# A change to a kernel

A Trainium2 kernel in raw Bass. Each change is traced through the code before it is run; then its result is given, and at the end why.

## The inputs

From the reference program:

~~~python
kernel_name = 'mk_audio_tower_d2_tok_audfeat512_r4_b7d00c'
~~~

The reference program's inputs, by name, type and shape:

~~~text
x: float32 [64, 256, 23]
L0_tok_W: float32 [128, 115]
L0_tok_b: float32 [128]
L0_tok_gamma: float32 [128]
L0_tok_beta: float32 [128]
L0_attn_W_proj: float32 [128, 128, 4]
L0_attn_W_filt: float32 [128, 128, 3]
L0_ffn_Wg: float32 [128, 8]
L0_ffn_W1: float32 [8, 128, 256]
L0_ffn_b1: float32 [8, 256]
L0_ffn_W2: float32 [8, 256, 128]
L0_ffn_b2: float32 [8, 128]
L1_attn_wq: float32 [128, 128]
L1_attn_bq: float32 [128]
L1_attn_wk: float32 [128, 128]
L1_attn_bk: float32 [128]
L1_attn_wv: float32 [128, 128]
L1_attn_bv: float32 [128]
L1_attn_wg: float32 [128, 128]
L1_attn_bg: float32 [128]
L1_ffn_Wg: float32 [128, 8]
L1_ffn_bg: float32 [8]
L1_ffn_W1: float32 [8, 128, 512]
L1_ffn_b1: float32 [8, 512]
L1_ffn_W2: float32 [8, 512, 128]
L1_ffn_b2: float32 [8, 128]
~~~

## The kernel

This version passes the check below. Parts that the changes do not touch are left out, as marked.

~~~python
from contextlib import ExitStack
import concourse.bass as bass
from concourse import mybir
FP32 = mybir.dt.float32
BF16 = mybir.dt.bfloat16
I32 = mybir.dt.int32
ALU = mybir.AluOpType
ACT = mybir.ActivationFunctionType
AX = mybir.AxisListType
B, T_IN, D_IN = 64, 256, 23
CTX = 5
L = T_IN - CTX + 1
HALF = L // 2
NT = 2 * B
TOK = B * L
F = 128
QT = 4
QN = QT * HALF
QF = QT * F
NQ = NT // QT
PATCH = CTX * D_IN
EPS = 1e-5
STAGES = 3
PAD = 3 * HALF
E = 8
TOPK = L * 2 // E
F0 = 256
F1 = 512
HEADS = 8
HD = F // HEADS
# ... lines 31 to 34 left out
RB = 256
# ... lines 36 to 44 left out
    def __init__(self, eng, sem, at=0, per=0, base=0):
        self.eng, self.sem, self.n, self.start = eng, sem, 0, at * per + base
# ... lines 47 to 51 left out
    def link(self, ins):
        self.sig(ins)
        self.wait()
class Tools:
    def __init__(self, nc, top):
        self.nc, self.top = nc, top
    def sem(self, name):
        return self.top.enter_context(self.nc.semaphore(name))
    def sb(self, ctx, name, shape, dt=FP32):
        return ctx.enter_context(self.nc.sbuf_tensor(name, list(shape), dt))
    def ps(self, ctx, name, dt=FP32):
        return ctx.enter_context(self.nc.psum_tensor(name, [128, 2048 // (4 if dt == FP32 else 2)], dt))
def tdnn(nc, k, d, ident, small, bn, fm, filt_dram):
    ctx = ExitStack()
    with ctx:
# ... lines 67 to 73 left out
        nhalf = k.sb(ctx, "nhalf", [F, 1])
# ... lines 75 to 80 left out
        consts = k.sem("consts")
# ... lines 82 to 96 left out
        def _(sp):
# ... lines 98 to 103 left out
            with sp.Fori(0, NQ // U) as i:
                for u in range(U):
                    sp.wait_ge(win_copied, i * U + u + 1)
                    for b in range(2):
                        at = d["x"][bass.ds((i * U + u) * (2 * T_IN * D_IN) + b * T_IN * D_IN, 1)]
                        src = bass.AP(at.tensor, at.offset, [[D_IN, HALF], [HALF * D_IN, 2], [1, PATCH]])
# ... lines 110 to 133 left out
        def _(act):
# ... lines 135 to 140 left out
            with act.Fori(0, NQ // U) as i:
# ... lines 142 to 144 left out
                for u in range(U):
                    act.wait_ge(y_done, i * U + u + 1)
                    apart(act)
                    act.activation(fm[:, bass.ds((i * U + u) * QN, QN)], p_y[u][:, 0:QN], ACT.Relu).then_inc(relu_done, 1)
        @block.gpsimd
        def _(pool):
            pool.memset(nhalf[:, :], -0.5).then_inc(nhalf_set, 1)
            pool.memset(filt[:, 0, :, 0:HALF], 0.0).then_inc(nhalf_set, 1)
            pool.memset(filt[:, 1, :, L:PAD], 0.0).then_inc(filt_zero, 1)
            pool.wait_ge(nhalf_set, 2)
            pool.wait_ge(bn_step, 2)
            pool.tensor_tensor(out=rs[:, 1:2], in0=rs[:, 0:1], in1=nhalf[:, :], op=ALU.pow).then_inc(rstd_done, 1)
        @block.vector
        def _(dve):
            for u in range(U):
                dve.memset(patch[:, u, :, PATCH:PATCH + 1], 1.0).then_inc(ones_set, 1)
            with dve.Fori(0, NQ) as i:
                dve.wait_ge(relu_done, i + 1 + U)
                dve.bn_stats(stats[:, bass.ds(i * 6, 6)], fm[:, bass.ds(i * QN, QN)]).then_inc(ones_set, 1)
# ... lines 164 to 167 left out
            dve.wait_ge(consts, 80)
# ... lines 169 to 172 left out
def first_norm(nc, k, d, ident, bn, fm, fm_rev, h0_dram):
    ctx = ExitStack()
    with ctx:
# ... lines 176 to 183 left out
        nhalf = k.sb(ctx, "nhalf_b", [HALF, QT])
# ... lines 185 to 195 left out
        xt_done = k.sem("xt_done")
# ... lines 197 to 200 left out
        def _(sp):
            with sp.Fori(0, NQ // U) as i:
                for u in range(U):
                    sp.wait_ge(ht_copied, i * U + u + 1 + U)
                    sp.dma_start(h0_dram[:, bass.ds((i * U + u) * QF, QF)], ht[:, u, :]).then_inc(h0_out[u], 16)
# ... lines 206 to 208 left out
        def _(pe):
            with pe.Fori(0, NQ // U) as i:
# ... lines 211 to 216 left out
                for u in range(U):
# ... lines 218 to 222 left out
                    m.then_inc(xt_done, 1)
        @block.scalar
        def _(act):
# ... lines 226 to 228 left out
            with act.Fori(0, NQ // U) as i:
                for u in range(U):
                    act.activation(hn[:, u, :], fm[:, bass.ds((i * U + u) * QN, QN)], ACT.Identity,
                                   bias=bn[:, 1:2], scale=bn[:, 0:1]).then_inc(hn_ready, 1)
# ... lines 233 to 236 left out
                for u in range(U):
                    act.wait_ge(xt_done, i * U + u + 1)
                    apart(act)
                    act.activation(fm[:, bass.ds((i * U + u) * QN, QN)], p_x[u][:, 0:QN], ACT.Copy).then_inc(fm_copied, 1)
        @block.gpsimd
        def _(pool):
            ch = Chain(pool, pool_step)
            ch.link(pool.memset(nhalf[:, :], -0.5))
            with pool.Fori(0, NQ // U) as i:
                for u in range(U):
# ... lines 247 to 250 left out
                    pool.tensor_tensor(out=lrs[:, u, :], in0=lve[:, u, :], in1=nhalf[:, :], op=ALU.pow).then_inc(rstd_done, 1)
        @block.vector
        def _(dve):
            dve.sem_inc(rev_copied, U)
            with dve.Fori(0, NQ // U) as i:
# ... lines 256 to 271 left out
                for u in range(U):
                    dve.wait_ge(fm_copied, i * U + u + 1)
                    rev = fm_rev[:, bass.ds((i * U + u) * QN, QN)].rearrange("p (j t) -> p j t", j=QT)
                    src = p_x[u][:, 0:QN].rearrange("p (j t) -> p j t", j=QT)[:, :, ::-1]
                    dve.tensor_copy(rev, src).then_inc(rev_copied, 1)
def convolutions(nc, k, d, fm, fm_rev, filt_dram, att_dram):
    ctx = ExitStack()
    with ctx:
# ... lines 280 to 284 left out
        NB = 8
# ... lines 286 to 305 left out
        def _(sp):
            sp.dma_start(w_proj[:, :, :, :], d["w_proj"]).then_inc(w_in, 16)
            with sp.Fori(0, NG) as g:
                for m in range(TILES):
                    s, c = m // (2 * NS), (m % (2 * NS)) * 2
                    kind, first = ((1, 0), (0, 1), (1, 0))[s]
                    at = filt_dram.ap().rearrange("r s c t -> (r s c t)")[
                        bass.ds(g * (CG * PAD) + ((kind * STAGES + s) * F + c) * PAD + first, 1)]
                    src = bass.AP(at.tensor, at.offset, [[1, HALF], [PAD, 2], [1, L]])
                    sp.wait_ge(conv_done, g * TILES + m + 1)
                    sp.dma_start(toep[:, m % TR, :, :], src).then_inc(toep_in[m % TR], 16)
        @block.tensor
        def _(pe):
            pe.wait_ge(w_in, 16)
            with pe.Fori(0, NG) as g:
                for n, (o, bg, half) in enumerate(banks()):
                    pe.wait_ge(proj_copied, g * BANKS + n + 1)
                    src = fm_rev if o else fm
# ... lines 324 to 349 left out
        def _(act):
            act.sem_inc(proj_copied, 4)
            with act.Fori(0, NG) as g:
                for n, (o, bg, half) in enumerate(banks()):
# ... lines 354 to 359 left out
                    src = p_p[n % 4][0:HALF, :].rearrange("t (b k) -> t k b", b=NB)
                    act.activation(dst, src, ACT.Copy).then_inc(proj_copied, 1)
# ... lines 362 to 371 left out
        def _(dve):
            dve.sem_inc(conv_done, TR)
            dve.sem_inc(prod_done, 4)
            with dve.Fori(0, NG) as g:
                for n in range(STEPS):
# ... lines 377 to 381 left out
                    if s < STAGES - 1:
                        dve.tensor_tensor(nxt, y, nxt, ALU.mult).then_inc(prod_done, 1)
# ... lines 384 to 389 left out
def attach_norm(nc, k, d, ident, h0_dram, att_dram, h, xf, s_tok):
    ctx = ExitStack()
    with ctx:
# ... lines 393 to 403 left out
        nhalf = k.sb(ctx, "nhalf_d", [HALF, QT])
        p_f = [k.ps(ctx, f"p_f{r}") for r in range(2)]
        p_x = [k.ps(ctx, f"p_xd{u}") for u in range(U)]
        p_l = [k.ps(ctx, f"p_l{r}") for r in range(2)]
        consts = k.sem("consts_d")
# ... lines 409 to 416 left out
        xt_done = k.sem("xt_done_d")
# ... lines 418 to 423 left out
        def _(sp):
            sp.dma_start(flip[:, :], d["flip"]).then_inc(consts, 16)
            sp.dma_start(wg0[:, :], d["wg0"]).then_inc(consts, 16)
            with sp.Fori(0, NQ // U) as i:
                for u in range(U):
                    sp.wait_ge(joined, i * U + u + 1)
                    sp.dma_start(h0[:, u, :], h0_dram[:, bass.ds((i * U + u) * QF, QF)]).then_inc(quad_in[u], 16)
# ... lines 431 to 434 left out
        def _(pe):
            pe.wait_ge(consts, 32)
            with pe.Fori(0, NQ // U) as i:
                for u in range(U):
# ... lines 439 to 441 left out
                    for j in range(QT):
                        b, half = j // 2, j % 2
# ... lines 444 to 446 left out
                for u in range(U):
# ... lines 448 to 453 left out
                    m.then_inc(xt_done, 1)
# ... lines 455 to 463 left out
        def _(act):
            act.sem_inc(xt_copied, U)
            with act.Fori(0, NQ // U) as i:
                for u in range(U):
# ... lines 468 to 470 left out
                    act.wait_ge(xt_done, n + 1)
                    act.activation(xt[:, u, :], p_x[u][:, 0:QN], ACT.Copy).then_inc(xt_copied, 1)
        @block.gpsimd
        def _(pool):
# ... lines 475 to 477 left out
            with pool.Fori(0, NQ // U) as i:
                pc = Chain(pool, pool_step, i, U, 1)
                for u in range(U):
# ... lines 481 to 483 left out
                    pool.tensor_tensor(out=lrs[:, u, :], in0=lve[:, u, :], in1=nhalf[:, :], op=ALU.pow).then_inc(rstd_done, 1)
                for u in range(U):
# ... lines 486 to 488 left out
                    pool.tensor_copy(xf[:, bass.ds(n * QN, QN)], xt[:, u, :]).then_inc(xf_copied, 1)
        @block.vector
        def _(dve):
            dve.sem_inc(joined, U)
            dve.sem_inc(log_copied, U)
            with dve.Fori(0, NQ // U) as i:
                ch = Chain(dve, dve_step, i, U)
                for u in range(U):
# ... lines 497 to 499 left out
                    dve.tensor_tensor(h[:, bass.ds(n * QF, QF)], p_f[u % 2][0:HALF, :], h0[:, u, :], ALU.add).then_inc(joined, 1)
# ... lines 501 to 517 left out
                for u in range(U):
# ... lines 519 to 521 left out
                    src = p_l[u % 2][0:HALF, 0:QT * E].rearrange("t (b h e) -> t h b e", b=2, h=2)
                    dve.tensor_copy(s_tok[:, :, bass.ds(n * 2, 2), :], src).then_inc(log_copied, 1)
def choose(nc, k, d, ident, h, s_tok, g_tok):
    ctx = ExitStack()
    with ctx:
        BG = 16
        NBG = B // BG
# ... lines 529 to 535 left out
        gate = k.sb(ctx, "gate", [128, NBG, L])
        ones = k.sb(ctx, "ones_e", [128, L])
# ... lines 538 to 540 left out
        p_s = [k.ps(ctx, f"p_s{r}") for r in range(2)]
        p_g = [k.ps(ctx, f"p_g{r}") for r in range(2)]
        p_b = [k.ps(ctx, f"p_b{r}") for r in range(4)]
# ... lines 544 to 546 left out
        probs = k.sem("probs")
# ... lines 548 to 570 left out
        def _(pe):
            pe.wait_ge(probs, 1)
# ... lines 573 to 587 left out
            for n in range(2 * NBG * 4):
                g, half, sub = n // 8, n // 4 % 2, n % 4
# ... lines 590 to 594 left out
        def _(dve):
            ch = Chain(dve, dve_step)
            ch.link(dve.tensor_reduce(mx[:, :], s_flat, AX.X, ALU.max))
            dve.tensor_tensor(s_flat, s_flat, mx[:, :].unsqueeze(2).to_broadcast([HALF, NT, E]), ALU.subtract).then_inc(shifted, 1)
# ... lines 599 to 601 left out
            dve.tensor_tensor(s_flat, s_flat, mx[:, :].unsqueeze(2).to_broadcast([HALF, NT, E]), ALU.mult).then_inc(probs, 1)
# ... lines 603 to 615 left out
            at = TOPK - 1 - 8 * (rounds - 1)
# ... lines 617 to 629 left out
            dve.tensor_tensor(gate[:, :, :], above[:, :, :], st[:, :, :], ALU.mult).then_inc(gates, NBG)
            for half in range(2):
                dve.wait_ge(g_t, half + 1)
                dve.tensor_copy(g_tok[:, half, :, :].rearrange("t b e -> t (b e)"), p_g[half][0:HALF, :])
            for n in range(2 * NBG * 4):
                g, half, sub = n // 8, n // 4 % 2, n % 4
                tiles = h[:, :].rearrange("t (b h f) -> t h b f", h=2, f=F)[:, half, g * BG + sub * 4:g * BG + sub * 4 + 4, :]
                dve.wait_ge(b2_done, n + 1)
                dve.tensor_tensor(tiles, p_b[n % 4][0:HALF, :].rearrange("t (b f) -> t b f", b=4), tiles, ALU.add).then_inc(b2_added, 1)
            dve.wait_ge(b2_added, 2 * NBG * 4)
def mixture0(nc, k, d, h, xf, g_tok):
    ctx = ExitStack()
    with ctx:
# ... lines 643 to 685 left out
        def _(act):
            act.sem_inc(gelu_done, 4)
            act.wait_ge(w_in, 48)
            with act.Fori(0, NQ) as i:
                for e in range(E):
                    n = i * E + e
                    act.wait_ge(w2_done, n + 1)
                    for c in range(CH):
                        act.wait_ge(w1_done, n * 2 + c + 1)
                        act.activation(hid[:, e % 4, c, :], p_1[e % 2][c][:, 0:QN], ACT.Gelu,
                                       bias=b1[:, e, c:c + 1]).then_inc(gelu_done, 1)
        @block.vector
        def _(dve):
            dve.sem_inc(w2_done, 4)
            dve.sem_inc(acc_done, 4)
            with dve.Fori(0, NQ) as i:
# ... lines 702 to 705 left out
                for e in range(E):
# ... lines 707 to 710 left out
                    for j in range(QT):
                        at = bass.ds(i * QF + j * F, F)
                        a = acc[:, j * F:(j + 1) * F]
                        m = dve.scalar_tensor_tensor(h[:, at] if e == E - 1 else a, p_2[e % 4][0:HALF, j * F:(j + 1) * F],
                                                     gq[:, j % 2, j // 2, e:e + 1], h[:, at] if e == 0 else a,
                                                     ALU.mult, ALU.add)
                    m.then_inc(acc_done, 1)
# ... lines 718 to 735 stand in the diff
                    k.sb(ctx, "lve_" + name, [HALF, 2, QT]), k.sb(ctx, "lrs_" + name, [HALF, 2, QT]))
        prep_norm = norm_buffers("p")
# ... lines 738 to 749 stand in the diff
        xrt = k.sb(ctx, "xrt", [F, QN])
        xs = k.sb(ctx, "xs", [HALF, 2, QF])
        lg = k.sb(ctx, "lg", [HALF, QT, E])
# ... lines 753 to 759 left out
        p_b = k.ps(ctx, "p_bq")
        p_s = [k.ps(ctx, f"p_sc{r}") for r in range(2)]
        p_o = [k.ps(ctx, f"p_o{u}") for u in range(2)]
        p_r = k.ps(ctx, "p_r")
# ... lines 764 to 769 stand in the diff
        pool_route = k.sem("pool_route")
        var_p = k.sem("var_p")
        var_r = k.sem("var_r")
        rstd_p = k.sem("rstd_p")
        rstd_r = k.sem("rstd_r")
        xn_ready = k.sem("xn_ready_g")
        xt_done = k.sem("xt_done_g")
        xt_copied = k.sem("xt_copied_g")
        q_done = k.sem("q_done")
        q_copied = k.sem("q_copied")
        k_done = k.sem("k_done")
        k_copied = k.sem("k_copied")
        vg_done = k.sem("vg_done")
        v_added = k.sem("v_added")
        silu_done = k.sem("silu_done")
        s_done = k.sem("s_done")
        decayed = k.sem("decayed")
        av_done = k.sem("av_done")
        h3_done = k.sem("h3_done")
        h3_out = [k.sem(f"h3_out{u}") for u in range(2)]
        xr_ready = k.sem("xr_ready")
        xr_done = k.sem("xr_done")
        xr_copied = k.sem("xr_copied")
        lg_done = k.sem("lg_done")
# ... lines 794 to 796 left out
        pre_done = k.sem("pre_done")
        idx_done = k.sem("idx_done")
# ... lines 799 to 811 stand in the diff
                sp.wait_ge(h3_done, q + 1 + 2)
                dst = h3_dram[bass.ds(q * QN, QN), :].rearrange("(j t) f -> t j f", j=QT)
# ... lines 814 to 817 left out
            for u in range(2):
                sp.wait_ge(h3_out[u], 16 * (NQ // 2 + 1))
# ... lines 820 to 826 stand in the diff
                for j in range(QT):
                    m = pe.transpose(p_a[:, j * HALF:(j + 1) * HALF], xn[:, u, j * F:(j + 1) * F], ident[0:HALF, 0:HALF])
                m.then_inc(xt_done, 1)
            def prep_q(q, u):
                pe.wait_ge(xt_copied, q + 1)
                pe.matmul(p_b[:, 0:QN], wq[:, :], xt[:, u, :], start=True, stop=True).then_inc(q_done, 1)
# ... lines 833 to 839 stand in the diff
                    for half in range(2):
                        j = 2 * b + half
                        m = pe.matmul((p_b, p_a)[b][0:HALF, half * 2 * F:(half + 1) * 2 * F],
                                      xt[:, u, j * HALF:(j + 1) * HALF], wvg[:, :], start=True, stop=True)
# ... lines 844 to 872 stand in the diff
                for j in range(QT):
                    m = pe.transpose(p_r[:, j * HALF:(j + 1) * HALF], xr[:, u, j * F:(j + 1) * F], ident[0:HALF, 0:HALF])
                m.then_inc(xr_done, 1)
            def route_logits(q):
# ... lines 877 to 889 stand in the diff
                        m = pe.matmul(to, ones[:, :], hot[:, i, :], start=(j == QT and i == 0), stop=(i == j - 1))
                m.then_inc(pre_done, 1)
            def quad(q, u, prep, route):
                for n in range(NH):
                    scores(q, u, n)
# ... lines 895 to 916 stand in the diff
            prep_v(0, 0)
            quad(0, 0, True, False)
# ... lines 919 to 926 left out
            route_places(NQ - 1)
        @block.scalar
        def _(act):
# ... lines 930 to 951 stand in the diff
                act.activation(xrt[:, :], p_r[:, 0:QN], ACT.Copy).then_inc(xr_copied, 1)
            def route_exp(q):
                act.wait_ge(z_ready, q + 1)
                act.activation(ez[:, :, :], lg[:, :, :], ACT.Exp).then_inc(ez_done, 1)
# ... lines 956 to 971 stand in the diff
            with act.Fori(1, NQ // 2 - 1) as t:
                quad(t * 2, 0, True, True)
                quad(t * 2 + 1, 1, True, True)
            quad(NQ - 2, 0, True, True)
            quad(NQ - 1, 1, False, True)
            route_x(NQ - 1)
# ... lines 978 to 985 stand in the diff
                apart(pool)
                ch = Chain(pool, step, q, 1)
                ch.link(pool.tensor_scalar(lve[:, u, :], lmv[:, u, :, 1], EPS, None, ALU.add))
                pool.tensor_tensor(out=lrs[:, u, :], in0=lve[:, u, :], in1=nhalf[:, :], op=ALU.pow).then_inc(done, 1)
            def send(q, u, t):
                if not (isinstance(q, int) and q == 0):
                    pool.wait_ge(sent[1 - u], (t + u) * 64)
                    pool.sem_inc(xs_free, 1)
                pool.wait_ge(idx_done, q + 2)
                apart(pool)
                for j in range(QT):
# ... lines 997 to 1006 stand in the diff
            quad(0, 0, 0, True, False)
            quad(1, 1, 0, True, True)
# ... lines 1009 to 1013 left out
            rstd(NQ - 1, 1, var_r, route_norm, pool_route, rstd_r)
            send(NQ - 1, 1, NQ // 2 - 1)
            for u in range(2):
# ... lines 1017 to 1028 stand in the diff
                lst, lmv, _, _ = bufs
                for j in range(QT):
                    m = dve.bn_stats(lst[:, u, j, :], src(j))
# ... lines 1032 to 1036 left out
            def normed(u, bufs, src, to):
                _, lmv, _, lrs = bufs
                for j in range(QT):
                    m = dve.tensor_scalar(to[:, u, j * F:(j + 1) * F], src(j), lmv[:, u, j, 0:1], lrs[:, u, j:j + 1],
                                          ALU.subtract, ALU.mult)
                return m
            def prep_stats(q, u):
                stats(Chain(dve, prep_step, q, 1), u, prep_norm, lambda j: h[:, bass.ds(q * QF + j * F, F)], var_p)
            def prep_xn(q, u):
                dve.wait_ge(xt_done, q + 1)
                dve.wait_ge(rstd_p, q + 1)
                apart(dve)
# ... lines 1049 to 1070 stand in the diff
                dve.wait_ge(xr_done, q + 1)
                dve.wait_ge(rstd_r, q + 1)
                normed(u, route_norm, lambda j: h3[:, u, j * F:(j + 1) * F], xr).then_inc(xr_ready, 1)
            def over_e(r):
                return r4[:, r, :].unsqueeze(2).to_broadcast([HALF, QT, E])
            def over_j(c):
# ... lines 1077 to 1083 stand in the diff
                dve.wait_ge(ez_done, q + 1)
                dve.tensor_reduce(r4[:, 1, :], ez[:, :, :], AX.X, ALU.add)
                ch.link(dve.tensor_reduce(r4[:, 2, :], ez[:, :, :], AX.X, ALU.max))
                dve.reciprocal(r4[:, 3, :], r4[:, 1, :])
                ch.link(dve.tensor_tensor(eq[:, :, :], ez[:, :, :], over_e(2), ALU.is_equal))
                dve.tensor_tensor(r4[:, 4, :], r4[:, 2, :], r4[:, 3, :], ALU.mult)
# ... lines 1090 to 1101 stand in the diff
                ch.link(dve.tensor_reduce(r4[:, 0, :], pz[:, :, :], AX.X, ALU.add))
                dve.tensor_copy(idx[:, u, :], r4[:, 0, :]).then_inc(idx_done, 1)
            ROUTE_LINKS = 11
# ... lines 1105 to 1125 stand in the diff
            prep_stats(0, 0)
            prep_xn(0, 0)
            prep_vg(0, 0)
# ... lines 1129 to 1131 left out
                quad(t * 2, 0, t, True, True)
                quad(t * 2 + 1, 1, t, True, True)
            quad(NQ - 2, 0, NQ // 2 - 1, True, True)
# ... lines 1135 to 1143 stand in the diff
    with ctx:
        zeros = k.sb(ctx, "zeros", [128, RB // 128 * F])
# ... lines 1146 to 1152 left out
        consts = k.sem("consts_h")
# ... lines 1154 to 1159 left out
        def _(pool):
            pool.memset(zeros[:, :], 0.0).then_inc(zero_set, 1)
        def rows(ap):
            return ap.rearrange("(p r) f -> p (r f)", p=128)
        @block.sync
        def _(sp):
            sp.dma_start(kk[:, :, :], d["kk"]).then_inc(consts, 16)
            sp.dma_start(v[:, 8, :], d["region"]).then_inc(consts, 16)
            sp.dma_start(v[:, 9, :], d["number"]).then_inc(consts, 16)
            sp.wait_ge(zero_set, 1)
            sp.dma_start(rows(h3_dram[TOK:TOK + RB, :]), zeros[:, :]).then_inc(zero_out, 16)
            sp.dma_start(rows(xs_dram[DUMMY_IN:DUMMY_IN + RB, :]), zeros[:, :]).then_inc(zero_out, 16)
            sp.wait_ge(ends_ready, 1)
            for e in range(E):
                row = sp.value_load(vi[0:1, 0, e:e + 1], min_val=e * REG, max_val=e * REG + TOK)
                sp.dma_start(rows(xs_dram[bass.ds(row, RB), :]), zeros[:, :]).then_inc(zero_out, 16)
            sp.wait_ge(zero_out, 16 * (E + 2))
        @block.vector
        def _(dve):
            ch = Chain(dve, step)
            count, tiles, off, first, ones, last, region, number = (v[:, r, :] for r in (0, 1, 2, 3, 4, 5, 8, 9))
            ch.link(dve.memset(ones, 1.0))
            dve.wait_ge(consts, 48)
# ... lines 1183 to 1208 left out
def mixture1(nc, k, d, ident, tab, xs_dram, h3_dram, out):
    ctx = ExitStack()
    with ctx:
# ... lines 1212 to 1291 left out
        def _(pe):
# ... lines 1293 to 1299 left out
            def first(t, u):
# ... lines 1301 to 1337 left out
        def _(act):
# ... lines 1339 to 1342 left out
            with act.Fori(0, NK // 2) as i:
                for u in range(2):
                    t = i * 2 + u
                    act.wait_ge(y_done, t + 1)
                    for c in range(CH):
                        if c % 2 == 0:
                            act.wait_ge(up_done, t * 2 + c // 2 + 1 + 4)
                        m = act.activation(hid[:, u, c, :], p_u[u][c // 2][:, c % 2 * RB:(c % 2 + 1) * RB], ACT.Relu,
                                           bias=b1e[:, u, c:c + 1])
# ... lines 1352 to 1354 left out
        def _(dve):
# ... lines 1356 to 1362 left out
            def result(t, r4, turn):
# ... lines 1364 to 1373 left out
                dve.tensor_tensor(res[:, r4, :, :], y[:, u, :, :], h3[:, r4, :, :], ALU.add).then_inc(res_done, 1)
# ... lines 1375 to 1388 left out
def audio_tower(nc, d, out):
    top = ExitStack()
    with top:
# ... lines 1392 to 1394 left out
        filt_dram = nc.dram_tensor("filt_dram", [2, STAGES, F, PAD], FP32)
        ident = k.sb(top, "ident", [128, 128])
        small = k.sb(top, "small", [128, 8])
# ... lines 1398 to 1418 left out
        retain_and_route(nc, k, d, ident, small, h, base, xs_dram, h3_dram)
        plan_tiles(nc, k, d, base, tab, xs_dram, h3_dram)
        mixture1(nc, k, d, ident, tab, xs_dram, h3_dram, out)
def constants():
    import numpy as np
    half = F // 2
    freqs = np.float32(10000.0) ** (-np.arange(half, dtype=np.float32) / np.float32(half))
# ... lines 1426 to 1436 stand in the diff
            "number": np.arange(E, dtype=np.float32)[None, :],
            "kk": np.repeat(np.arange(NK, dtype=np.float32), E).reshape(1, NK, E)}
    return {**more, "ident": np.eye(128, dtype=np.float32), "flip": np.eye(HALF, dtype=np.float32)[::-1].copy(), "pe_t": np.ascontiguousarray(pe.T)}
def kernel(**inputs):
    import numpy as np
    import concourse.bacc as bacc
    from concourse.bass_utils import run_bass_kernel_spmd
    a = {n: np.asarray(v) for n, v in inputs.items()}
    rows = constants()
    rows["x"] = a["x"].reshape(-1)
    rows["tok_w"] = np.concatenate([a["L0_tok_W"].T, a["L0_tok_b"][None, :]], axis=0)
    even = rows.pop("even")
    rows["small"] = np.stack([a["L0_tok_gamma"], a["L0_tok_beta"], even, (even == 0).astype(np.float32), a["L1_attn_bq"],
# ... lines 1450 to 1467 left out
    rows = {n: np.ascontiguousarray(v) for n, v in rows.items()}
# ... lines 1469 to 1475 left out
~~~

## The check

Each version is built for the chip and then run in the instruction-level simulator with its race detector on. The run must end, and the outputs must be finite and agree with the reference within bounds. A version can fail by a data race, a semaphore race, a deadlock, NaN or inf, wrong values, a read of memory that it has not written, or a refusal by the build. The simulator fills memory that was never written with NaN and refuses most reads of bytes that still belong to an earlier tile. The race detector takes semaphore waits and drains, with what follows from them, as order. Queue order serves between TensorE's matmuls and transposes, except in the row-tile case below; on another engine it does not order a compute instruction's write after an earlier compute instruction's read, whatever the distance. It also counts as data races, when nothing orders them, two engines on one PSUM bank and 32-partition quadrant, reads included; two matmuls from different row tiles of one tiling mode into one bank and quadrant; and two Pool instructions in which different Q7 cores both read or both write the same 16 partitions, the cores being counted from each operand's start partition. A wait on an engine's compute instruction covers its earlier compute instructions. Most reads of SBUF or PSUM bytes last written under another tensor's name are refused, padding included.

## Change 1, to the kernel above

~~~diff
--- before.py
+++ after.py
@@ -718,18 +718,21 @@
 def retain_and_route(nc, k, d, ident, small, h, base, xs_dram, h3_dram):
     ctx = ExitStack()
     with ctx:
-        W = 3 * HALF
+        HG = 4
+        STEP = [(b, jt, it, g) for b in range(2) for jt, it in ((0, 0), (1, 0), (1, 1)) for g in range(HEADS // HG)]
+        NH = len(STEP)
+        WL = 96
         wq = k.sb(ctx, "wq", [F, F])
         wk = k.sb(ctx, "wk", [F, F])
         wvg = k.sb(ctx, "wvg", [F, 2 * F])
         bvg = k.sb(ctx, "bvg", [HALF, 2 * F])
-        wg1 = k.sb(ctx, "wg1", [F, E])
+        wg1 = k.sb(ctx, "wg1", [F, WL])
         bg1 = k.sb(ctx, "bg1", [HALF, E])
         prio = k.sb(ctx, "prio", [HALF, E])
         before_f = k.sb(ctx, "before_f", [HALF, HALF])
         before = k.sb(ctx, "before", [HALF, HALF], BF16)
         ones = k.sb(ctx, "ones_g", [HALF, HALF], BF16)
-        decay = k.sb(ctx, "decay", [HALF, HEADS, W])
+        decay = k.sb(ctx, "decay", [HALF, 2, HEADS, HALF])
         nhalf = k.sb(ctx, "nhalf_g", [HALF, QT])
         def norm_buffers(name):
             return (k.sb(ctx, "lst_" + name, [HALF, 2, QT, 6]), k.sb(ctx, "lmv_" + name, [HALF, 2, QT, 2]),
@@ -738,12 +741,12 @@
         route_norm = norm_buffers("r")
         xn = k.sb(ctx, "xn_g", [HALF, 2, QF])
         xt = k.sb(ctx, "xt_g", [F, 2, QN])
-        q_even = k.sb(ctx, "q_even", [F, 2, QN])
-        q_odd = k.sb(ctx, "q_odd", [F, 2, QN])
+        qm = k.sb(ctx, "qm", [F, 2, HEADS, QN])
         kt = k.sb(ctx, "kt", [F, 2, QN])
-        vg = k.sb(ctx, "vg", [HALF, 2, QT, 2 * F])
+        vp = k.sb(ctx, "vp", [HALF, 2, QT, HEADS, F])
+        gate = k.sb(ctx, "gate_g", [HALF, QF])
         silu = k.sb(ctx, "silu", [HALF, 2, QF])
-        probs = k.sb(ctx, "probs_g", [HALF, 4, W])
+        probs = k.sb(ctx, "probs_g", [HALF, 4, QN])
         gated = k.sb(ctx, "gated", [HALF, QF])
         h3 = k.sb(ctx, "h3", [HALF, 2, QF])
         xr = k.sb(ctx, "xr", [HALF, 2, QF])
@@ -764,6 +767,7 @@
         p_l = k.ps(ctx, "p_lr")
         consts = k.sem("consts_g")
         set_up = k.sem("set_up")
+        wg1_cleared = k.sem("wg1_cleared")
         prep_step = k.sem("prep_step")
         route_step = k.sem("route_step")
         pool_prep = k.sem("pool_prep")
@@ -799,13 +803,13 @@
         sent = [k.sem(f"sent{u}") for u in range(2)]
         xs_free = k.sem("xs_free")
         block = ctx.enter_context(nc.Block())
-        NH = 2 * HEADS
-        HEAD = [2 * (n % 4) + n // 4 % 2 for n in range(NH)]
         @block.sync
         def _(sp):
-            for name, to in (("wq", wq), ("wk", wk), ("wvg", wvg), ("wg1", wg1), ("before", before_f)):
+            for name, to in (("wq", wq), ("wk", wk), ("wvg", wvg), ("before", before_f)):
                 sp.dma_start(to[:, :], d[name]).then_inc(consts, 16)
-            sp.dma_start(decay[:, :, :], d["decay"]).then_inc(consts, 16)
+            sp.dma_start(decay[:, :, :, :], d["decay"]).then_inc(consts, 16)
+            sp.wait_ge(wg1_cleared, 1)
+            sp.dma_start(wg1[:, 0:E], d["wg1"]).then_inc(consts, 16)
             for name, to, n in (("bvg", bvg, 2 * F), ("bg1", bg1, E), ("prio", prio, E), ("region", base, E)):
                 sp.dma_start(to[:, :], bass.AP(d[name].tensor, 0, [[0, HALF], [1, n]])).then_inc(consts, 16)
             def store(q, u):
@@ -820,7 +824,7 @@
         @block.tensor
         def _(pe):
             pe.wait_ge(consts, 160)
-            pe.wait_ge(set_up, 3)
+            pe.wait_ge(set_up, 5)
             def prep_x(q, u):
                 pe.wait_ge(xn_ready, q + 1)
                 pe.wait_ge(v_added, q * 2 + 2)
@@ -833,7 +837,7 @@
             def prep_k(q, u):
                 pe.matmul(p_a[:, 0:QN], wk[:, :], xt[:, u, :], start=True, stop=True).then_inc(k_done, 1)
             def prep_v(q, u):
-                pe.wait_ge(q_copied, q * 2 + 2)
+                pe.wait_ge(q_copied, q + 1)
                 for b in range(2):
                     if b:
                         pe.wait_ge(k_copied, q + 1)
@@ -844,29 +848,27 @@
                     m.then_inc(vg_done, 1)
             def scores(q, u, n):
                 if n == 0:
-                    pe.wait_ge(q_copied, q * 2 + 2)
+                    pe.wait_ge(q_copied, q + 1)
                     pe.wait_ge(k_copied, q + 1)
                 pe.wait_ge(decayed, q * NH + n + 1)
-                b, head = n // HEADS, HEAD[n]
-                rows = slice(head // 2 * 32, head // 2 * 32 + 32)
-                qq = (q_even, q_odd)[head % 2]
-                at = b * L
-                pe.matmul(p_s[n % 2][0:HALF, 0:HALF], kt[rows, u, at:at + HALF], qq[rows, u, at:at + HALF],
-                          start=True, stop=True)
-                pe.matmul(p_s[n % 2][0:HALF, HALF:W], kt[rows, u, at + HALF:at + L], qq[rows, u, at:at + L],
+                b, jt, it, g = STEP[n]
+                pe.matmul(p_s[n % 2][0:HALF, 0:QN], kt[:, u, (2 * b + jt) * HALF:(2 * b + jt + 1) * HALF],
+                          qm[:, u, g * HG:(g + 1) * HG, (2 * b + it) * HALF:(2 * b + it + 1) * HALF],
                           start=True, stop=True).then_inc(s_done, 1)
             def values(q, u, n):
                 if n == 0:
                     pe.wait_ge(h3_done, q + 1)
                     pe.wait_ge(v_added, q * 2 + 2 + 2)
                 pe.wait_ge(decayed, q * NH + n + 1 + 2)
-                b, head = n // HEADS, HEAD[n]
-                pr = probs[:, n % 4, :]
-                hd = slice(head * HD, (head + 1) * HD)
-                to = [p_o[u][0:HALF, (2 * b + half) * F + head * HD:(2 * b + half) * F + (head + 1) * HD] for half in range(2)]
-                pe.matmul(to[0], pr[:, 0:HALF], vg[:, u, 2 * b, hd], start=True, stop=False)
-                pe.matmul(to[0], pr[:, HALF:2 * HALF], vg[:, u, 2 * b + 1, hd], start=False, stop=True)
-                pe.matmul(to[1], pr[:, 2 * HALF:W], vg[:, u, 2 * b + 1, hd], start=True, stop=True).then_inc(av_done, 1)
+                b, jt, it, g = STEP[n]
+                first, last = jt == it and g == 0, jt == 1 and g == HEADS // HG - 1
+                flat = vp[:, u, 2 * b + jt, :, :].rearrange("t h x -> t (h x)")
+                for c in range(HG):
+                    head = g * HG + c
+                    at = head * (F - HD)
+                    m = pe.matmul(p_o[u][0:HALF, (2 * b + it) * F:(2 * b + it + 1) * F], probs[:, n % 4, c * HALF:(c + 1) * HALF],
+                                  flat[:, at:at + F], start=(first and c == 0), stop=(last and c == HG - 1))
+                m.then_inc(av_done, 1)
             def route_x(q, u):
                 pe.wait_ge(xr_ready, q + 1)
                 pe.wait_ge(xr_copied, q + 1)
@@ -877,13 +879,13 @@
                 pe.wait_ge(xr_copied, q + 2)
                 pe.wait_ge(idx_done, q + 1)
                 for j in range(QT):
-                    m = pe.matmul(p_l[0:HALF, j * E:(j + 1) * E], xrt[:, j * HALF:(j + 1) * HALF], wg1[:, :],
+                    m = pe.matmul(p_l[0:HALF, j * WL:(j + 1) * WL], xrt[:, j * HALF:(j + 1) * HALF], wg1[:, :],
                                   start=True, stop=True)
                 m.then_inc(lg_done, 1)
             def route_places(q):
                 pe.wait_ge(hot_ready, q + 1)
                 for j in range(QT + 1):
-                    to = p_l[0:HALF, (QT + j) * E:(QT + j + 1) * E]
+                    to = p_l[0:HALF, QT * WL + j * E:QT * WL + (j + 1) * E]
                     if j < QT:
                         m = pe.matmul(to, before[:, :], hot[:, j, :], start=True, stop=(j == 0))
                     for i in range(j):
@@ -895,22 +897,22 @@
                     if n:
                         values(q, u, n - 1)
                     if prep:
+                        if n == 3:
+                            prep_x(q + 1, 1 - u)
                         if n == 5:
-                            prep_x(q + 1, 1 - u)
-                        if n == 8:
                             prep_q(q + 1, 1 - u)
+                        if n == 6:
+                            prep_k(q + 1, 1 - u)
                         if n == 9:
-                            prep_k(q + 1, 1 - u)
-                        if n == 12:
                             prep_v(q + 1, 1 - u)
                     if route:
                         if n == 6:
                             route_x(q - 1, 1 - u)
-                        if n == 10:
+                        if n == 8:
                             route_logits(q - 1)
+                        if n == 11:
+                            route_places(q - 1)
                 values(q, u, NH - 1)
-                if route:
-                    route_places(q - 1)
             prep_x(0, 0)
             prep_q(0, 0)
             prep_k(0, 0)
@@ -930,22 +932,27 @@
             act.sem_inc(xr_copied, 1)
             for u in range(2):
                 act.sem_inc(h3_out[u], 16)
-            act.wait_ge(set_up, 3)
+            act.wait_ge(set_up, 5)
             def prep_x(q, u):
                 act.wait_ge(vg_done, q * 2 + 2)
                 act.wait_ge(xt_done, q + 1 + 2)
                 act.activation(xt[:, u, :], p_a[:, 0:QN], ACT.Copy).then_inc(xt_copied, 1)
-            def prep_qk(q, u):
+            def prep_q(q, u):
                 act.wait_ge(s_done, q * NH + NH)
                 act.wait_ge(q_done, q + 1)
-                act.activation(q_even[:, u, :], p_b[:, 0:QN], ACT.Identity, bias=small[:, 6:7], scale=small[:, 2:3]).then_inc(q_copied, 1)
-                act.activation(q_odd[:, u, :], p_b[:, 0:QN], ACT.Identity, bias=small[:, 7:8], scale=small[:, 3:4]).then_inc(q_copied, 1)
+                for head in range(HEADS):
+                    rows, odd = slice(head // 2 * 32, head // 2 * 32 + 32), head % 2
+                    m = act.activation(qm[rows, u, head, :], p_b[rows, 0:QN], ACT.Identity, bias=small[rows, 6 + odd:7 + odd],
+                                       scale=small[rows, 2 + odd:3 + odd])
+                m.then_inc(q_copied, 1)
+            def prep_k(q, u):
+                act.wait_ge(s_done, q * NH + NH)
                 act.wait_ge(k_done, q + 1)
                 act.activation(kt[:, u, :], p_a[:, 0:QN], ACT.Identity, bias=small[:, 5:6]).then_inc(k_copied, 1)
             def prep_silu(q, u):
                 act.wait_ge(h3_done, q + 1)
                 act.wait_ge(v_added, q * 2 + 2 + 2)
-                act.activation(silu[:, u, :].rearrange("t (j f) -> t j f", j=QT), vg[:, u, :, F:2 * F], ACT.Silu).then_inc(silu_done, 1)
+                act.activation(silu[:, u, :], gate[:, :], ACT.Silu).then_inc(silu_done, 1)
             def route_x(q):
                 act.wait_ge(lg_done, q + 1)
                 act.wait_ge(xr_done, q + 1 + 2)
@@ -956,16 +963,18 @@
             def quad(q, u, prep, route):
                 if prep:
                     prep_x(q + 1, 1 - u)
+                    prep_q(q + 1, 1 - u)
                 if route:
                     route_x(q - 1)
                 if prep:
-                    prep_qk(q + 1, 1 - u)
+                    prep_k(q + 1, 1 - u)
                 if route:
                     route_exp(q - 1)
                 if prep:
                     prep_silu(q + 1, 1 - u)
             prep_x(0, 0)
-            prep_qk(0, 0)
+            prep_q(0, 0)
+            prep_k(0, 0)
             prep_silu(0, 0)
             quad(0, 0, True, False)
             quad(1, 1, True, True)
@@ -978,8 +987,9 @@
             route_exp(NQ - 1)
         @block.gpsimd
         def _(pool):
-            pool.memset(nhalf[:, :], -0.5).then_inc(set_up, 1)
-            pool.wait_ge(set_up, 3)
+            pool.memset(nhalf[:, :], -0.5)
+            pool.memset(vp[:, :, :, :, :], 0.0).then_inc(set_up, 1)
+            pool.wait_ge(set_up, 5)
             def rstd(q, u, var, bufs, step, done):
                 _, lmv, lve, lrs = bufs
                 pool.wait_ge(var, q + 1)
@@ -997,10 +1007,10 @@
                     pool.indirect_dma_start(xs_dram[:, :], bass.IndirectOffsetOnAxis(ap=idx[:, u, j:j + 1], axis=0),
                                             xs[:, u, j * F:(j + 1) * F], None).then_inc(sent[u], 16)
             def quad(q, u, t, prep, route):
+                if prep:
+                    rstd(q + 1, 1 - u, var_p, prep_norm, pool_prep, rstd_p)
                 if route:
                     rstd(q - 1, 1 - u, var_r, route_norm, pool_route, rstd_r)
-                if prep:
-                    rstd(q + 1, 1 - u, var_p, prep_norm, pool_prep, rstd_p)
                 if route:
                     send(q - 1, 1 - u, t - 1 if u == 0 else t)
             rstd(0, 0, var_p, prep_norm, pool_prep, rstd_p)
@@ -1017,12 +1027,14 @@
                 pool.wait_ge(sent[u], 64 * (NQ // 2))
         @block.vector
         def _(dve):
-            for s, n in ((xt_done, 2), (vg_done, 4), (v_added, 2), (s_done, 32), (decayed, 2), (av_done, 32),
-                         (h3_done, 2), (xr_done, 2), (lg_done, 1), (idx_done, 1), (xs_free, 2)):
+            for s, n in ((xt_done, 2), (vg_done, 4), (v_added, 2), (s_done, 2 * NH), (decayed, 2), (av_done, 2 * NH),
+                         (h3_done, 2), (xr_done, 2), (lg_done, 1), (silu_done, 1), (idx_done, 1), (xs_free, 2)):
                 dve.sem_inc(s, n)
+            dve.memset(wg1[:, :], 0.0).then_inc(wg1_cleared, 1)
+            dve.memset(qm[:, :, :, :], 0.0).then_inc(set_up, 1)
             dve.wait_ge(consts, 160)
             dve.tensor_copy(before[:, :], before_f[:, :])
-            dve.memset(ones[:, :], 1.0)
+            dve.memset(ones[:, :], 1.0).then_inc(set_up, 1)
             dve.tensor_tensor(small[:, 6:7], small[:, 4:5], small[:, 2:3], ALU.mult).then_inc(set_up, 1)
             dve.tensor_tensor(small[:, 7:8], small[:, 4:5], small[:, 3:4], ALU.mult).then_inc(set_up, 1)
             def stats(ch, u, bufs, src, var):
@@ -1049,22 +1061,29 @@
                 normed(u, prep_norm, lambda j: h[:, bass.ds(q * QF + j * F, F)], xn).then_inc(xn_ready, 1)
             def prep_vg(q, u):
                 dve.wait_ge(av_done, q * NH + NH)
+                dve.wait_ge(silu_done, q + 1)
                 for b in range(2):
                     dve.wait_ge(vg_done, q * 2 + b + 1 + 4)
                     src = (p_b, p_a)[b][0:HALF, :].rearrange("t (j n) -> t j n", j=2)
-                    dve.tensor_tensor(vg[:, u, 2 * b:2 * b + 2, :], src,
-                                      bvg[:, :].unsqueeze(1).to_broadcast([HALF, 2, 2 * F]), ALU.add).then_inc(v_added, 1)
+                    for half in range(2):
+                        dve.tensor_tensor(vp[:, u, 2 * b + half, :, 0:HD], src[:, half, 0:F].rearrange("t (h x) -> t h x", h=HEADS),
+                                          bvg[:, 0:F].rearrange("t (h x) -> t h x", h=HEADS), ALU.add)
+                    dve.tensor_tensor(gate[:, b * 2 * F:(b + 1) * 2 * F].rearrange("t (j f) -> t j f", j=2), src[:, :, F:2 * F],
+                                      bvg[:, F:2 * F].unsqueeze(1).to_broadcast([HALF, 2, F]), ALU.add).then_inc(v_added, 1)
             def decaying(q, n):
-                dve.wait_ge(av_done, q * NH + n + 29)
-                dve.wait_ge(s_done, q * NH + n + 1 + 32)
-                dve.tensor_tensor(probs[:, n % 4, :], p_s[n % 2][0:HALF, 0:W], decay[:, HEAD[n], :], ALU.mult).then_inc(decayed, 1)
+                _, jt, it, g = STEP[n]
+                dve.wait_ge(av_done, q * NH + n - 3 + 2 * NH)
+                dve.wait_ge(s_done, q * NH + n + 1 + 2 * NH)
+                dve.tensor_tensor(probs[:, n % 4, :], p_s[n % 2][0:HALF, 0:QN],
+                                  decay[:, jt - it, g * HG:(g + 1) * HG, :].rearrange("t h x -> t (h x)"), ALU.mult).then_inc(decayed, 1)
             def finish(ch, q, u, t):
-                dve.wait_ge(av_done, q * NH + NH + 32)
-                dve.wait_ge(silu_done, q + 1)
+                dve.wait_ge(av_done, q * NH + NH + 2 * NH)
+                dve.wait_ge(silu_done, q + 1 + 1)
                 ch.link(dve.tensor_tensor(gated[:, :], p_o[u][0:HALF, :], silu[:, u, :], ALU.mult))
                 dve.wait_ge(h3_out[u], t * 16 + 16)
                 apart(dve)
                 dve.tensor_tensor(h3[:, u, :], gated[:, :], h[:, bass.ds(q * QF, QF)], ALU.add).then_inc(h3_done, 1)
+            def route_stats(ch, q, u):
                 dve.wait_ge(h3_done, q + 1 + 2)
                 stats(ch, u, route_norm, lambda j: h3[:, u, j * F:(j + 1) * F], var_r)
             def route_xn(q, u):
@@ -1077,7 +1096,7 @@
                 return c[:, :].unsqueeze(1).to_broadcast([HALF, QT, E])
             def logits(ch, q):
                 dve.wait_ge(lg_done, q + 1 + 1)
-                ch.link(dve.tensor_tensor(lg[:, :, :], p_l[0:HALF, 0:QT * E].rearrange("t (j e) -> t j e", j=QT), over_j(bg1), ALU.add))
+                ch.link(dve.tensor_tensor(lg[:, :, :], p_l[0:HALF, 0:QT * WL].rearrange("t (j e) -> t j e", j=QT)[:, :, 0:E], over_j(bg1), ALU.add))
                 ch.link(dve.tensor_reduce(r4[:, 0, :], lg[:, :, :], AX.X, ALU.max))
                 dve.tensor_tensor(lg[:, :, :], lg[:, :, :], over_e(0), ALU.subtract).then_inc(z_ready, 1)
             def choice(ch, q, u):
@@ -1090,12 +1109,13 @@
                 ch.link(dve.tensor_tensor(eq[:, :, :], eq[:, :, :], over_j(prio), ALU.mult))
                 ch.link(dve.tensor_reduce(r4[:, 5, :], eq[:, :, :], AX.X, ALU.max))
                 dve.tensor_tensor(hot[:, :, :], eq[:, :, :], over_e(5), ALU.is_equal).then_inc(hot_ready, 1)
+            def rows(q, u):
                 dve.wait_ge(xs_free, q + 1)
                 dve.tensor_tensor(xs[:, u, :].rearrange("t (j f) -> t j f", j=QT), xr[:, u, :].rearrange("t (j f) -> t j f", j=QT),
                                   r4[:, 4, :].unsqueeze(2).to_broadcast([HALF, QT, F]), ALU.mult)
             def places(ch, q, u):
                 dve.wait_ge(pre_done, q + 1)
-                pl = p_l[0:HALF, QT * E:(2 * QT + 1) * E]
+                pl = p_l[0:HALF, QT * WL:QT * WL + (QT + 1) * E]
                 ch.link(dve.tensor_tensor(pz[:, :, :], pl[:, 0:QT * E].rearrange("t (j e) -> t j e", j=QT), over_j(base), ALU.add))
                 dve.tensor_tensor(base[:, :], pl[:, QT * E:(QT + 1) * E], base[:, :], ALU.add)
                 ch.link(dve.tensor_tensor(pz[:, :, :], pz[:, :, :], hot[:, :, :], ALU.mult))
@@ -1105,21 +1125,27 @@
             def quad(q, u, t, prep, route):
                 if route:
                     ch = Chain(dve, route_step, q - 1, ROUTE_LINKS)
-                    finish(ch, q - 1, 1 - u, t - 1 if u == 0 else t)
-                if prep:
-                    prep_stats(q + 1, 1 - u)
                 for n in range(NH):
                     decaying(q, n)
-                    if prep and n == 2:
-                        prep_xn(q + 1, 1 - u)
-                    if route and n == 2:
-                        route_xn(q - 1, 1 - u)
-                    if route and n == 10:
-                        logits(ch, q - 1)
-                    if route and n == 12:
-                        choice(ch, q - 1, 1 - u)
-                    if prep and n == 13:
-                        prep_vg(q + 1, 1 - u)
+                    if prep:
+                        if n == 0:
+                            prep_stats(q + 1, 1 - u)
+                        if n == 2:
+                            prep_xn(q + 1, 1 - u)
+                        if n == 10:
+                            prep_vg(q + 1, 1 - u)
+                    if route:
+                        if n == 1:
+                            finish(ch, q - 1, 1 - u, t - 1 if u == 0 else t)
+                        if n == 3:
+                            route_stats(ch, q - 1, 1 - u)
+                        if n == 5:
+                            route_xn(q - 1, 1 - u)
+                        if n == 8:
+                            logits(ch, q - 1)
+                        if n == 9:
+                            choice(ch, q - 1, 1 - u)
+                            rows(q - 1, 1 - u)
                 if route:
                     places(ch, q - 1, 1 - u)
                     assert ch.n == ROUTE_LINKS
@@ -1135,9 +1161,11 @@
             quad(NQ - 1, 1, NQ // 2 - 1, False, True)
             ch = Chain(dve, route_step, NQ - 1, ROUTE_LINKS)
             finish(ch, NQ - 1, 1, NQ // 2 - 1)
+            route_stats(ch, NQ - 1, 1)
             route_xn(NQ - 1, 1)
             logits(ch, NQ - 1)
             choice(ch, NQ - 1, 1)
+            rows(NQ - 1, 1)
             places(ch, NQ - 1, 1)
 def plan_tiles(nc, k, d, base, tab, xs_dram, h3_dram):
     ctx = ExitStack()
@@ -1426,11 +1454,8 @@
     phi = np.arange(L, dtype=np.float32)[:, None] * freqs.astype(np.float32)[None, :]
     pe = np.concatenate([np.sin(phi), np.cos(phi)], axis=-1).astype(np.float32)
     gamma = 1.0 - 2.0 ** (-5.0 - np.arange(HEADS, dtype=np.float64))
-    decay = np.zeros((HALF, HEADS, 3 * HALF), np.float32)
-    for first, j0, width in ((0, 0, HALF), (HALF, HALF, L)):
-        rel = (np.arange(HALF)[:, None] + j0) - np.arange(width)[None, :]
-        for n in range(HEADS):
-            decay[:, n, first:first + width] = np.where(rel >= 0, gamma[n] ** np.maximum(rel, 0), 0.0) / np.sqrt(HD)
+    rel = np.arange(HALF)[:, None, None, None] - np.arange(HALF) + HALF * np.arange(2)[:, None, None]
+    decay = (np.where(rel >= 0, gamma[:, None] ** np.maximum(rel, 0), 0.0) / np.sqrt(HD)).astype(np.float32)
     even = (np.arange(F) // HD % 2 == 0).astype(np.float32)
     more = {"decay": decay, "even": even, "before": np.triu(np.ones((HALF, HALF), np.float32), 1),
             "prio": (E - np.arange(E, dtype=np.float32))[None, :], "region": (REG * np.arange(E, dtype=np.float32))[None, :],
~~~

### Trace

1. The hunks, in the diff's order.
- Constants and buffers: `HG=4`, `STEP`, `NH=12`, `WL=96`; `wg1` widened, `decay` reshaped, `qm`, `vp`, `gate` new, `probs` wider; `q_even`, `q_odd`, `vg` gone.
- Semaphores and SP: `wg1_cleared` new; the `wg1` load moves behind it.
- PE: `set_up` target 5, `q_copied` one per quad, new `scores` and `values`, `p_l` columns, new positions in `quad`.
- ACT: `prep_qk` split into `prep_q` (eight activations) and `prep_k`; `prep_silu` reads `gate`.
- Pool: `vp` memset; order of the two `rstd` calls.
- DVE: initial counts, memsets, `prep_vg`, `decaying`, `finish` split from `route_stats`, `rows` split from `choice`, `p_l` views, positions in `quad`.
- Host: `decay` as a 4-D array.

2. Setup counts. `consts`: wq, wk, wvg, before, decay, wg1 and four broadcasts are 10 loads, 160, as awaited. `set_up`: Pool's `vp` memset, `qm`, `ones`, `small[:,6:7]` and `small[:,7:8]` make 5. Both targets are full totals, so no wait can be met by a different subset.

3. Is the `wg1` load ordered with its memset? `sp.wait_ge(wg1_cleared, 1)` precedes the DMA, and DVE raises it before its own `consts` wait, so there is neither a race nor a cycle. Columns 8 to 95 hold zeros, under that name, and PE waits on both semaphores.

4. Does DVE overwrite `vp` before Pool's memset lands? DVE never waits on `set_up`. Its writes in `prep_vg` come after `vg_done`, and real `vg_done` increments come from PE after `pe.wait_ge(set_up, 5)`. For q=0 the target is 0+0+1+4=5 against an initial 4, so one real increment is needed. Ordered. ACT's writes into `qm` follow `act.wait_ge(set_up, 5)`, after DVE's memset.

5. Space. HALF=126, QN=504, QF=512. `qm` takes 2*8*504*4=32256 B, `vp` 32768, `probs` 8064, `decay` 8064, `gate` 2048. With the other printed buffers the function uses about 122 KB, and `h` adds 65536: about 187 KB. The Trainium skill's SBUF page gives about 208 KiB usable. Whether `xf` is still allocated lies in omitted lines; it is not passed to this function. No refusal follows from printed lines.

6. `scores`. STEP for b=0 is (0,0,g0),(0,0,g1),(1,0,g0),(1,0,g1),(1,1,g0),(1,1,g1). The stationary operand is [128,126], the moving one [128,4,126]=504 columns, the output 504 fp32 = 2016 B, inside one bank. Only the element counts of a 2-D output and a 3-D moving operand agree; nothing printed forbids that. Each head's `qm` has its 32 rows written with the even or odd mask and the other 96 rows zero from the memset, so K=128 gives that head alone. The slices start at 0, 32, 64, 96, with `p_b`, `small` and `qm` on the same partitions.

7. `decay` values. `rel` is p - f + 126*d, shape (126,2,1,126); with `gamma[:,None]` it becomes (126,2,8,126), the tile's shape. The old table gave key half j0 plus p minus query index, with keys at or after queries; `jt - it` is 0 or 1 and selects the same value. Pairs (0,0),(1,0),(1,1) are the old three blocks.

8. `values`. Could the window `at = head*112`, 128 wide, catch another head? V of a head sits at head*128, hence offset 16*head in the window, the right output columns. The preceding block ends at 128*head-112; for head 7 that is 784, equal to the start 7*112=784. The next block starts at or past the window's end. Only zeros otherwise.

9. Accumulation flags. For it=0, start falls on (0,0,g0), c=0, and stop on (1,0,g1), c=3. For it=1, start is (1,1,g0) and stop (1,1,g1). `first_mm` clears the whole bank's bits, by the PSUM page of the Trainium skill, but each start comes after the previous column group is complete. Bits for all 128 columns are set by the start, so later heads add.

10. Slot reuse in the main pipeline. `decaying(q,n)` needs a real `av_done` of q*12+n-3, so step n-4 has left `probs[n%4]`; 12 is a multiple of 4 and 2. `scores` n needs step n-2 decayed before rewriting `p_s[n%2]`. `prep_q(q+1)` on ACT needs real `s_done` of (q+1)*12-12, so `qm[1-u]` of q-1 is free. `prep_vg(q+1)` needs real `av_done` q*12, so `vp[1-u]` is free.

11. Is the single `gate` overwritten early? `prep_vg(q)` waits `silu_done` q+1 with initial 1, so silu of q-1 has finished. `finish` now waits `q + 1 + 1`, the shifted count. `prep_silu(q)` waits real `v_added` 2q+2; that increment sits on the last instruction of each b, covering the two `vp` writes before it.

12. Banks `p_a`, `p_b`. PE `prep_q` writes `p_b` after `prep_x` waited real `v_added` 2q, so DVE has read it. `prep_v` b=0 waits `q_copied` q+1, raised by the eighth activation, which covers the other seven. b=1 waits `k_copied`. `prep_k` rewrites `p_a` after `xt_copied`. Closed.

13. Bank `p_l`. Logits occupy columns 0..383, places 384..423, under 512. The DVE view with stride 96 takes `0:E`. `route_places` waits `hot_ready`, after the logits read; `route_logits` waits `idx_done`, after the places reads and `base` update.

14. Deadlock walk for a middle quad q. DVE: n=0 `prep_stats` raises `var_p`; Pool, now first in `rstd` prep, answers; n=1 `finish(q-1)` needs all values of q-1, issued at the end of PE's previous quad; n=2 `prep_xn`. PE n=3 `prep_x` needs it and DVE needed only scores 2. ACT `prep_x` and `prep_q` follow PE n=3 and n=5. DVE n=3 `route_stats`, n=5 `route_xn` after Pool's second `rstd`; PE n=6 issues `prep_k`, then `route_x` waits `xr_ready`. ACT `route_x`, then `prep_k`, finds both. PE n=8 `route_logits` follows `values` 7; DVE n=8 `logits` waits for it, having needed just scores 8. DVE n=9 `choice` waits ACT `route_exp`, whose predecessors are done by PE n=6.

15. Tail of that walk. PE n=9 `prep_v` precedes DVE n=10 `prep_vg`. PE n=11 issues scores 11, waits decayed 10, then `hot_ready` from DVE n=9, already passed. DVE `places` waits `pre_done`. `rows(q-1)` needs a real `xs_free` of q-2, raised by Pool in the previous quad. The last quad drops prep only; omitted PE tail lines are not judged. The prologue gives `prep_vg(0,0)` 12 against 24 and 1 against 1. No cycle.

16. DVE hazards from the moves. `rows` reads `r4[:,4,:]` after the later links of `choice`, whose waits cover its write. `xr` is rewritten two quads on, after `places` links. `gated` is rewritten after `route_stats` waits `h3_done`. Chain count: 1+1+2+4+3=11, equal to `ROUTE_LINKS`, in unchanged chain order.

17. Weighing. No fault was met. The riskiest new access is the read of `vp` windows, where DVE writes over Pool's zeros without a direct wait; `pe.wait_ge(set_up, 5)` ahead of the PE work that feeds `vg_done` closes it. Residual doubt is total space and the builder's view of the 3-D moving operand. The forecast is a pass.

Verdict before the run: it passes the check (chance of passing: 82 in 100).

### Result

The version passed the check.

## Why change 1 passed

A near version failed with a semaphore race:

~~~text
SemaphoreRace: SP (I-3545) waits for semaphore $178 set_up >= 1, which can be met by Pool (I-4648) (incremented it to 1) and also by DVE (I-4837) (incremented it to 2), DVE (I-4838) (incremented it to 3): on hardware the wait may pass after either.
~~~

From that version to this one:

~~~diff
--- before.py
+++ after.py
@@ -768,4 +768,5 @@
         consts = k.sem("consts_g")
         set_up = k.sem("set_up")
+        wg1_cleared = k.sem("wg1_cleared")
         prep_step = k.sem("prep_step")
         route_step = k.sem("route_step")
@@ -808,5 +809,5 @@
                 sp.dma_start(to[:, :], d[name]).then_inc(consts, 16)
             sp.dma_start(decay[:, :, :, :], d["decay"]).then_inc(consts, 16)
-            sp.wait_ge(set_up, 1)
+            sp.wait_ge(wg1_cleared, 1)
             sp.dma_start(wg1[:, 0:E], d["wg1"]).then_inc(consts, 16)
             for name, to, n in (("bvg", bvg, 2 * F), ("bg1", bg1, E), ("prio", prio, E), ("region", base, E)):
@@ -824,5 +825,5 @@
         def _(pe):
             pe.wait_ge(consts, 160)
-            pe.wait_ge(set_up, 6)
+            pe.wait_ge(set_up, 5)
             def prep_x(q, u):
                 pe.wait_ge(xn_ready, q + 1)
@@ -932,5 +933,5 @@
             for u in range(2):
                 act.sem_inc(h3_out[u], 16)
-            act.wait_ge(set_up, 6)
+            act.wait_ge(set_up, 5)
             def prep_x(q, u):
                 act.wait_ge(vg_done, q * 2 + 2)
@@ -989,5 +990,5 @@
             pool.memset(nhalf[:, :], -0.5)
             pool.memset(vp[:, :, :, :, :], 0.0).then_inc(set_up, 1)
-            pool.wait_ge(set_up, 6)
+            pool.wait_ge(set_up, 5)
             def rstd(q, u, var, bufs, step, done):
                 _, lmv, lve, lrs = bufs
@@ -1030,5 +1031,5 @@
                          (h3_done, 2), (xr_done, 2), (lg_done, 1), (silu_done, 1), (idx_done, 1), (xs_free, 2)):
                 dve.sem_inc(s, n)
-            dve.memset(wg1[:, :], 0.0).then_inc(set_up, 1)
+            dve.memset(wg1[:, :], 0.0).then_inc(wg1_cleared, 1)
             dve.memset(qm[:, :, :, :], 0.0).then_inc(set_up, 1)
             dve.wait_ge(consts, 160)
~~~

The easiest place to break is the load `sp.dma_start(wg1[:, 0:E], d["wg1"])`, which must land after `dve.memset(wg1[:, :], 0.0)`; otherwise the memset can wipe the weights. `sp.wait_ge(wg1_cleared, 1)` keeps it right, because that semaphore has one incrementer, the memset itself.

In the near version the memset raised `set_up`, and SP waited for `set_up` >= 1. Pool's `vp` memset and several DVE instructions raise `set_up` too. The message says the wait can be met by Pool (I-4648), or by DVE (I-4837) and DVE (I-4838); I-4837 is likely the `wg1` memset and I-4838 the `qm` memset. Where Pool comes first, as the counts in the message show, SP can load `wg1` before it is cleared.

The deciding rule is behind the message: an increment that a wait does not count, but that can help meet it in place of one that it counts, must be ordered after the wait or after the increments that it counts, and here Pool's and DVE's are ordered neither way. The other `set_up` waits in the passing version ask for 5, the full total: Pool's `vp` memset, `qm`, `ones` and two `small` products. The near version's 6 was the same list plus the `wg1` memset, so those waits were full totals as well. Only the partial wait was at fault.

The new `vp`, `qm` and `gate` reuse is also ordered, by `set_up`, `av_done`, `s_done` and `silu_done`.

On a chip. No chip run of this version is shown, and a pass in the simulator leaves that open.

The trace in hindsight. The outcome was reached by sound causes. Step 3 decided it, with step 2: `wg1_cleared` orders load after memset, and the `set_up` targets are full totals. Step 3 does not say that the semaphore has a single incrementer, which is what the near version lacked; step 17 names `vp` as riskiest instead. Step 3's "PE waits on both semaphores" holds only for `consts` and `set_up`: PE never waits on `wg1_cleared`, and the memset is ordered before PE's reads through the `wg1` load counted in `consts`.

Recounted: 10 loads make 160, five `set_up` increments, and 121120 B of printed buffers, 186656 B with `h`. Step 16's count of 11 takes one link in `stats` from left-out lines, and step 5 left unprinted buffers open. The pass settles the doubts over space and over the 3-D moving operand, for the build and simulator only.

To carry over. When a change adds a memset that a DMA must follow, check that the DMA's wait counts an increment that covers the memset, such as its own or one on a later compute instruction of its engine, and that the wait is on a semaphore that only that instruction raises, or for the full total of a shared one, or that every increment it does not count is ordered after the wait or after those it counts. Without that order, a wait for a partial count on a semaphore raised by several engines can be met by the wrong increment.
